# A change to a kernel

A Trainium2 kernel in raw Bass. Each change is traced through the code before it is run; then its result is given, and at the end why.

## The inputs

From the reference program:

~~~python
kernel_name = 'mk_recurrent_d1_jaxref_r2_9564ea'
_drawn_inputs = setup_inputs
def setup_inputs(seed: int=0):
    np.random.seed(seed)
    _w = jnp.asarray
    def _L0_attn_setup():
        import jax, jax.numpy as jnp
        import numpy as np
        D_MODEL = 1024
        N_HEADS = 16
        HEAD_DIM = D_MODEL // N_HEADS
        SCALE = HEAD_DIM ** (-0.5)
        key = jax.random.key(seed)
        ks = jax.random.split(key, 9)
        B, L, D = (4, 2048, D_MODEL)
        s = 1.0 / np.sqrt(D)
        inp = {'x': jax.random.normal(ks[0], (B, L, D), dtype=jnp.float32)}
        inp['Wq'] = jax.random.normal(ks[1], (D, D), dtype=jnp.float32) * s
        inp['bq'] = jnp.zeros((D,), dtype=jnp.float32)
        inp['Wk'] = jax.random.normal(ks[2], (D, D), dtype=jnp.float32) * s
        inp['bk'] = jnp.zeros((D,), dtype=jnp.float32)
        inp['Wv'] = jax.random.normal(ks[3], (D, D), dtype=jnp.float32) * s
        inp['bv'] = jnp.zeros((D,), dtype=jnp.float32)
        inp['Wo'] = jax.random.normal(ks[4], (D, D), dtype=jnp.float32) * s
        inp['bo'] = jnp.zeros((D,), dtype=jnp.float32)
        return inp
    _L0_attn_in = _L0_attn_setup()
    def _L0_ffn_setup():
        import jax, jax.numpy as jnp
        import numpy as np
        E = 8
        K = 2
        CAP = 256
        H = 1024
        F = 4096
        key = jax.random.key(seed)
        ks = jax.random.split(key, 6)
        inp = {'hidden_states': jax.random.normal(ks[0], (2, 512, H), jnp.float32), 'router_w': jax.random.normal(ks[1], (E, H), jnp.float32) * (0.01 / np.sqrt(H)), 'w1': jax.random.normal(ks[2], (F, H), jnp.float32) * (1.0 / np.sqrt(H)), 'b1': jax.random.normal(ks[3], (F,), jnp.float32) * 0.01, 'w2': jax.random.normal(ks[4], (H, F), jnp.float32) * (1.0 / np.sqrt(F)), 'b2': jax.random.normal(ks[5], (H,), jnp.float32) * 0.01}
        return inp
    _L0_ffn_in = _L0_ffn_setup()
    _d = {'L0_attn_x': _L0_attn_in['x'], 'L0_attn_Wq': _L0_attn_in['Wq'], 'L0_attn_bq': _L0_attn_in['bq'], 'L0_attn_Wk': _L0_attn_in['Wk'], 'L0_attn_bk': _L0_attn_in['bk'], 'L0_attn_Wv': _L0_attn_in['Wv'], 'L0_attn_bv': _L0_attn_in['bv'], 'L0_attn_Wo': _L0_attn_in['Wo'], 'L0_attn_bo': _L0_attn_in['bo'], 'L0_ffn_router_w': _L0_ffn_in['router_w'], 'L0_ffn_w1': _L0_ffn_in['w1'], 'L0_ffn_b1': _L0_ffn_in['b1'], 'L0_ffn_w2': _L0_ffn_in['w2'], 'L0_ffn_b2': _L0_ffn_in['b2']}
    _x0 = _d['L0_attn_x']
    _d['L0_attn_x'] = jax.random.normal(jax.random.fold_in(jax.random.key(seed), 1), (4, 1024, 1024), dtype=_x0.dtype)
    del _x0
    return _d
def setup_inputs(seed=0):
    import zlib
    import numpy as np
    out = dict(_drawn_inputs(seed))
    spreads = {'L0_attn_bq': (0.0, 0.432),
     'L0_attn_bk': (0.0, 0.333),
     'L0_attn_bv': (0.0, 0.1),
     'L0_attn_bo': (0.0, 2.0)}
    factors = {'L0_ffn_b1': 8.0, 'L0_ffn_b2': 8.0}
    for name, (base, spread) in spreads.items():
        noise = np.random.default_rng([zlib.crc32(name.encode()), seed]).standard_normal(out[name].shape)
        drawn = base * np.exp(spread * noise) if base else spread * noise
        out[name] = jnp.asarray(drawn.astype(out[name].dtype))
    for name, factor in factors.items():
        out[name] = (out[name] * factor).astype(out[name].dtype)
    return out
~~~

## The kernel

This version passes the check below. Parts that the changes do not touch are left out, as marked.

~~~python
from contextlib import ExitStack
import numpy as np
import concourse.bass as bass
from concourse import mybir
F32 = mybir.dt.float32
F16 = mybir.dt.float16
I32 = mybir.dt.int32
U32 = mybir.dt.uint32
ALU = mybir.AluOpType
ACT = mybir.ActivationFunctionType
AX = mybir.AxisListType
ds = bass.ds
# ... lines 13 to 22 left out
CH = D // P
# ... lines 24 to 65 left out
def build(nc, x, x_t, w_kv, router, w_up, w_down, b_k, b_v, b_q, b_o, b_1, b_2, out):
# ... lines 67 to 77 left out
    with ExitStack() as ctx:
# ... lines 79 to 82 left out
        arena = sb("arena", [P, 33 * 1024], F32)
# ... lines 84 to 180 left out
        before = xnT_f[:, 13568:13568 + P // 2].bitcast(F16)
# ... lines 182 to 229 left out
        wkv_hi, wkv_ready = sem("wkv_hi"), sem("wkv_ready")
# ... lines 231 to 258 left out
        kvq_loaded = [sem(f"kvq_loaded{f}") for f in range(KQ)]
        phi_ready, ctx_ready = sem("phi_ready"), sem("ctx_ready")
        g_sum, g_hi, g_lo = sem("g_sum"), sem("g_hi"), sem("g_lo")
        down_done, down_added = sem("down_done"), sem("down_added")
        row_loaded, s_stored = sem("row_loaded"), sem("s_stored")
        copied = sem("copied")
        gate_ready, fin_ready = sem("gate_ready"), sem("fin_ready")
        fs_loaded = [sem(f"fs_loaded{i}") for i in range(HALF_TILES)]
        fin_stored = [sem(f"fin_stored{i}") for i in range(PAIRS)]
        block = ctx.enter_context(nc.Block())
        INV_XW = 1.0 / (XS * WS)
        INV_XM = 1.0 / (XS * WM)
        ORDER = tuple(range(GROUPS)) + (1, 2, 3, 4, 5, 0) + tuple(range(6, GROUPS))
        AGAIN = GROUPS + 5
        def weights_of(k):
            return 2 * ORDER[k // 2] + k % 2
        def is_attention(n):
            return n % GROUPS >= FFN_GROUPS
        def attention_quad(k):
            return 4 * (k // (2 * GROUPS)) + k % (2 * GROUPS) - 2 * FFN_GROUPS
        def in_line(k):
            return k % 2 == 1 or k // 2 % GROUPS == 0
        def made(k):
            return ("11", "22", "12", "S2", "S1", "S4", "S3") if in_line(k) else DOWN_A_ORDER
        DOWN_A_ORDER = tuple(DOWN_A)
        def made_count(k, name):
            return 7 * k + made(k).index(name) + 1
        def ended_before(k):
            return k - 1 if k % (2 * GROUPS) and (k % 2 == 0 or k % (2 * GROUPS) == 1) else None
        def f_chunk(k, name):
            w = ORDER[k // 2]
            w = w if w < FFN_GROUPS else w - FFN_GROUPS
            return 4 * w + 2 * (name[1] == "2") + k % 2
        def slots(k, name):
            at = (k // (2 * GROUPS)) * 2 * BLOCK + (name[0] == "2") * BLOCK
            return slice(at, at + BLOCK)
        def up_at(a):
            return part(4, 1)[:, 0:BLOCK] if a == US - 1 else up_stage[a % US]
        def split_up(k, j):
            return 7 * (k if k < 2 * GROUPS else 2 * GROUPS + k % 2) + j
        def splits_next(k):
            return k == 0 or k % 2 == 1 and (k < 2 * GROUPS - 1 or k == 2 * AGAIN - 1)
        def splits_under(n):
            return n < GROUPS - 1 or n == AGAIN - 1
        def downs_under(n):
            if n % GROUPS == GROUPS - 2:
                return {3: (0,), 4: (1,), 5: (2,), 6: (3,)}
            return {3: (0,), 5: (1,)}
        def downs_in(k):
            if k == 0:
                return 0, (0, 1)
            if k % 2 and k < 2 * GROUPS:
                return (k - 1) // 2, {2 * GROUPS - 1: (4, 5, 6), 2 * GROUPS - 3: ()}.get(k, (2, 3))
            if k == 2 * GROUPS - 2:
                return k // 2 - 1, (2, 3, 4, 5, 6)
            return k // 2 - 1, (4, 5, 6) if 0 < k < 2 * GROUPS else ()
        def behind_adds(k):
            return {2 * FFN_GROUPS: (6,), 2 * GROUPS - 2: (5, 6), 2 * GROUPS - 1: (5, 6)}.get(k, ())
        X_ORDER = (0, 1, 2, 3, 6, 7, 8, 9, 10, 4, 5, 11, 14, 15, 12, 13) + tuple(range(16, 32))
        VALUES = ("11", "22", "12", "21")
        LAST = STEPS - 1
        def last_at(j, t):
            return 14 * LAST + 14 * (t // 2) + 2 * LAST_ADDS[t // 2].index(j) + t % 2
        LAST_ADDS = ((1, 2, 3, 0, 4, 5, 6), (1, 0, 2, 3, 4, 5, 6))
        LAST_TILES = (0, 1, 4, 5, 2, 3, 6, 7)
        def chain_bank(k):
            return out_bank(k % 2)
        def other_bank(k):
            return out_bank(1 - k % 2)
        P7_BANK, P4_BANK = out_bank(2), out_bank(3)
        DOWN_IN_CHAIN = (False, True, True, True, True, False, False)
        def down_banks(j, h):
            return bank[h if DOWN_IN_CHAIN[j] else 2 + h]
        def quad_before(n):
            return 2 * n + (1 if n % GROUPS == GROUPS - 1 else 2)
        def scores(u):
            return bank[2][:, u * BLOCK:(u + 1) * BLOCK]
        def by_token(u):
            n = (BLOCK // P) * (EXPERTS + 1)
            return bank[0][:, u * BLOCK:u * BLOCK + n].rearrange("p (t e) -> p t e", e=EXPERTS + 1)
# ... lines 339 to 346 stand in the diff
            copy(xT[u][:, s // 2, c, :], both[:, :, 0, :])
            copy(xnT[:, s // 2, c, at], both[:, :, 1, :]).then_inc(signal, 1)
        @block.sync
        def _(sp):
            def load_xt(b, half):
                if b >= 2:
                    sp.wait_ge(scores_done if half else xt_half, b - 1)
                c = slice(CH // 2 * half, CH // 2 * (half + 1))
                sp.dma_start(xt_in[b % 2][:, c, :], x_t[b][:, c, :]).then_inc((xt_late if half else xt_loaded)[b % 2], 16)
            def load_wkv(q):
                if q >= WL:
                    sp.wait_ge(wkv_ready, q - WL + 1)
                sp.dma_start(kv_stage[q], w_kv[q]).then_inc(wkv_loaded[q % WL], 16)
            sp.dma_start(xt_in[0][:, 0:2, :], x_t[0][:, 0:2, :]).then_inc(xt_first, 16)
            sp.dma_start(xt_in[0][:, 2:4, :], x_t[0][:, 2:4, :]).then_inc(xt_loaded[0], 16)
            load_xt(0, 1)
            load_xt(1, 0)
            load_xt(1, 1)
# ... lines 365 to 371 stand in the diff
                        load_wkv(q)
            sp.wait_ge(wkv_ready, SOON + 1)
            sp.dma_start(bk_row, b_k.to_broadcast((P, D))).then_inc(rows_loaded, 16)
            sp.wait_ge(wkv_ready, SOON + 2)
            sp.dma_start(bv_row, b_v.to_broadcast((P, D))).then_inc(v_row_loaded, 16)
            sp.dma_start(bq_c[:, :], b_q).then_inc(biases_loaded, 16)
            sp.dma_start(b1_c[:, :], b_1).then_inc(biases_loaded, 16)
            sp.wait_ge(tables_ready, 2)
            pairs = sp.value_load(loops_i[0:1, 0:1], min_val=2, max_val=TILES // 2)
            sp.wait_ge(tables_ready, 3)
            tails = sp.value_load(loops_i[0:1, 1:2], min_val=1, max_val=SLOT_TILES + 1)
            def tile(t, u):
                sp.wait_ge(kxlo_ready, t + 1)
                apart(sp)
                sp.dma_start(x_in[u], x_tiles[(t + 2) % TILES]).then_inc(kx_loaded[u], 16)
                at = sp.value_load(start_i[0:1, ds(t, 1)], min_val=0, max_val=SLOTS)
                sp.wait_ge(win_ready, t + 2)
                sp.wait_ge(win_stored, 16 * t + 32)
                sp.wait_ge(tail_stored, 16 * tails + 16)
                apart(sp)
                sp.dma_start(win_dram[:, :, ds(at, P)], window[u]).then_inc(win_stored, 16)
            for t in range(2):
                tile(t, t)
            with sp.Fori(1, pairs) as g:
                for u in range(2):
                    tile(2 * g + u, u)
            def load_up_op(a):
                k, j = a // 7 % (2 * GROUPS), a % 7
                name = UP_A[j]
                if a >= US:
                    b = a - US
                    sp.wait_ge(up_w[b % 7], 16 * ((b // 7 if b // 7 < 2 * GROUPS else 2 * AGAIN + b // 7 - 2 * GROUPS) + 1))
                if name[0] == "S":
                    stored(sp, UNITS.index(("up", k, 1)) + 1)
                src = (up_sums if name[0] == "S" else w_up)[k, :, UP_AT[name], :]
                sp.dma_start(up_at(a), src).then_inc(up_loaded[a % US], 16)
            def load_down_op(d):
                n, j = d // 7, d % 7
                name = B_OF[DOWN[j]]
                if d >= DS:
                    sp.wait_ge(down_w[(d - DS) % 7], 16 * ((d - DS) // 7 + 1))
                if name[0] == "T":
                    stored(sp, UNITS.index(("down", n, 3)) + 1)
                src = (down_sums[n] if name[0] == "T" else w_down[n].rearrange("p (b c) n -> p b (c n)", b=4))
                sp.dma_start(down_stage[d % DS], src[:, DOWN_AT[name], :]).then_inc(down_loaded[d % DS], 16)
            def save_up(k, products):
                for j in products:
                    if 7 * k + j + US < 14 * GROUPS:
                        load_up_op(7 * k + j + US)
                    if k > 1:
                        sp.wait_ge(up_w[j], 16 * (k + 1))
                        sp.dma_start(up_dram[k, j], up_ring(j)).then_inc(up_saved[j], 16)
            def save_down(n, products):
                for j in products:
                    if 7 * n + j + DS < 7 * GROUPS:
                        load_down_op(7 * n + j + DS)
                    sp.wait_ge(down_w[j], 16 * (n + 1))
                    sp.dma_start(down_dram[n, j], down_ring[:, j]).then_inc(down_saved[j], 16)
            def load_row(src):
                sp.dma_start(b_row, src.to_broadcast((P, D))).then_inc(row_loaded, 16)
            def load_up(k):
                for j in range(7):
                    sp.wait_ge(up_done, 7 * (k - 1) + j + 1)
                    sp.dma_start(up_ring(j), up_dram[weights_of(k), j]).then_inc(up_w[j], 16)
            def load_down(n):
                for j in range(7):
                    sp.wait_ge(down_done, 28 * (n - 1) + 4 * j + 4)
                    sp.dma_start(down_ring[:, j], down_dram[ORDER[n], j]).then_inc(down_w[j], 16)
            def load_s(half, tiles):
                for i in tiles:
                    sp.dma_start(fs(i, half), s_dram[HALF_TILES * half + i]).then_inc(fs_loaded[i], 16)
            sp.wait_ge(proj_done, 8 * pairs)
            for a in range(US):
                load_up_op(a)
            sp.wait_ge(stage_act, 4 * pairs + 2)
            sp.wait_ge(stage_dve, 6 * pairs + 2)
            for c, at, n in ((0, 0, BLOCK), (4, 0, 2 * BLOCK)):
                for h in (HI, LO):
                    sp.dma_start(xraw_dram[c // 4][:, h, :, 0:n], xnT[:, h, c:c + 4, 2 * BLOCK + at:2 * BLOCK + at + n])\
                      .then_inc(xraw_saved if c else x11_saved, 16)
# ... lines 452 to 546 left out
        def _(pool):
# ... lines 548 to 580 left out
            pool.wait_ge(wkv_ready, 12)
            nc.gpsimd.memset(window[0], 0.0).then_inc(win_ready, 1)
            pool.wait_ge(wkv_ready, 2 * CH)
# ... lines 584 to 690 left out
        def _(act):
# ... lines 692 to 697 left out
            for b, weights in enumerate(WKV_BEHIND):
# ... lines 699 to 706 left out
                for q in weights:
# ... lines 708 to 713 left out
            for q in WKV_LAST:
                high_wkv(q)
            act.wait_ge(wkv_ready, SOON)
# ... lines 717 to 1007 left out
        def _(dve):
# ... lines 1009 to 1059 left out
            def low_wkv(q):
                dve.wait_ge(wkv_hi, q + 1)
                nc.vector.scalar_tensor_tensor(wkv[:, q, LO, :], kv_stage[q], WS, wkv[:, q, HI, :],
                                               ALU.mult, ALU.subtract).then_inc(wkv_ready, 1)
            for b, weights in enumerate(WKV_BEHIND):
# ... lines 1065 to 1088 left out
                for q in weights:
# ... lines 1090 to 1114 left out
            for q in WKV_LAST:
# ... lines 1116 to 1158 left out
            dve.wait_ge(wkv_ready, 2 * CH)
# ... lines 1160 to 1547 left out
                for n in range(n0, n0 + GROUPS):
                    if n < n0 + GROUPS - 1:
                        quad(2 * n + 2)
                        down(n)
                        quad(2 * n + 3)
                    else:
                        last_down(n)
        @block.tensor
        def _(pe):
            mm = nc.tensor.matmul
            def scores_by_expert(u, chunks):
                for c in chunks:
                    g = c % (P // GROUP)
                    ins = mm(scores(u)[g * GROUP:(g + 1) * GROUP, :], rw_f[:, c, :], xt_in[u][:, c, :],
                             start=(c < P // GROUP), stop=(c >= CH - P // GROUP), skip_group_check=True)
                return ins
            def second_half(u, loaded, chunks):
                pe.wait_ge(xt_late[u], 16 * loaded)
                return scores_by_expert(u, chunks)
            def scores_by_token(u, b):
                pe.wait_ge(scores_read, b + 1)
                pe.wait_ge(logits_read, b + 1)
                for t in range(BLOCK // P):
                    ins = mm(by_token(u)[:, t, :], by_expert[u][:, t * P:(t + 1) * P], meet, start=True, stop=True)
                ins.then_inc(logits_done, 1)
            def block_scores(u, b, loaded):
                pe.wait_ge(xt_loaded[u], 16 * loaded)
                scores_by_expert(u, range(CH // 2)).then_inc(xt_half, 1)
                scores_by_token(1 - u, b - 1)
            pe.wait_ge(zeros_ready, 1)
            zeros = nothing.bitcast(F16)
            for _ in range(8):
                mm(out_bank(2), zeros[:, 0:P], zeros, start=True, stop=True)
            pe.wait_ge(zeros_ready, 2)
            pe.wait_ge(pool_consts, 1)
            pe.wait_ge(xt_first, 16)
            scores_by_expert(0, range(CH // 4))
            pe.wait_ge(xt_loaded[0], 16)
            scores_by_expert(0, range(CH // 4, CH // 2)).then_inc(xt_half, 1)
            pe.wait_ge(pool_consts, 2)
            pe.wait_ge(zeros_ready, 3)
            mm(bank[3][:, 0:EXPERTS], ones_f, rw_chunks[:, :, 0], start=True, stop=True).then_inc(sums_w_done, 1)
            second_half(0, 1, range(CH // 2, CH)).then_inc(scores_done, 1)
            pe.wait_ge(zeros_ready, 4)
            with pe.Fori(0, TOKEN_BLOCKS // 2 - 1) as g:
                for u in (1, 0):
                    block_scores(u, 2 * g + 2 - u, g + 2 - u)
                    second_half(u, g + 2 - u, range(CH // 2, CH)).then_inc(scores_done, 1)
            block_scores(1, TOKEN_BLOCKS - 1, TOKEN_BLOCKS // 2)
            second_half(1, TOKEN_BLOCKS // 2, range(CH // 2, CH - 2))
            pe.wait_ge(const_ready, 1)
            for h in (HI, LO):
                pe.wait_ge(kxlo_ready if h else kxhi_ready, 1)
                for c in range(CH):
                    ins = mm(TRANSPOSED[h][:, c * P:(c + 1) * P], x_hl[0][:, h, c * P:(c + 1) * P], ident[:, :],
                             start=True, stop=True)
                ins.then_inc(stage_done, 1)
            scores_by_expert(1, range(CH - 2, CH)).then_inc(scores_done, 1)
            def project_chunks(u, n, chunks):
                e = slice((n % 2) * BLOCK, (n % 2 + 1) * BLOCK)
                for c in chunks:
                    for i, (a, b) in enumerate(PASSES):
                        ins = mm(out_bank(n), xT[u][:, a, c, :], wkv[:, (n // 2) * CH + c, b, e],
                                 start=(c == 0 and i == 0), stop=(c == CH - 1 and i == 2), skip_group_check=True)
                return ins
            pe.wait_ge(stage_act, 1)
            pe.wait_ge(wkv_ready, CH)
            pe.wait_ge(logits_read, TOKEN_BLOCKS + 1)
            project_chunks(0, 0, range(2))
            scores_by_token(1, TOKEN_BLOCKS - 1)
            project_chunks(0, 0, range(2, CH)).then_inc(proj_done, 1)
            pe.wait_ge(chosen_ready, TOKEN_BLOCKS)
            picks = chosen[:, :, :, :].rearrange("p k e t -> p (k e t)")
            pe.wait_ge(scores_read, TOKEN_BLOCKS)
            mm(out_bank(4), before[:, :], picks, start=True, stop=True)
            mm(out_bank(5), ones[:, :], picks, start=True, stop=True).then_inc(places_ready, 1)
            pe.wait_ge(logits_read, TOKEN_BLOCKS + 2)
            project_chunks(0, 1, range(CH)).then_inc(proj_done, 1)
            pe.wait_ge(wkv_ready, CH + CH // 2)
            project_chunks(0, 2, range(CH // 2))
# ... lines 1628 to 1634 stand in the diff
            def select_x(u, s, pair):
                for c in range(4):
                    cc = 4 * (s % 2) + c
                    ins = mm(bank[pair][:, c * 2 * P:(c + 1) * 2 * P], x_hl[u][:, s // 2, cc * P:(cc + 1) * P],
                             select[u][:, :, :].rearrange("p w t -> p (w t)"), start=True, stop=True)
                ins.then_inc(stage_done, 1)
            pe.wait_ge(select_ready, 1)
            for h in (HI, LO):
                for c in range(CH):
                    ins = mm(KEPT[h][:, c * P:(c + 1) * P], x_hl[0][:, h, c * P:(c + 1) * P], select[0][:, 1, :],
                             start=True, stop=True)
                ins.then_inc(stage_done, 2 if h == LO else 1)
            def project(u, t, n):
                pe.wait_ge(proj_read, 4 * t + n + 1)
                project_chunks(u, n, range(CH)).then_inc(proj_done, 1)
            def sum_kv(u, par, n):
                for c in range(CH):
                    for h in (HI, LO):
                        ins = mm(bank[2 + u][:, c * P:(c + 1) * P], kv_hl[:, h, c * P:(c + 1) * P], upto[par][:, :],
                                 start=(h == HI), stop=(h == LO))
                ins.then_inc(stage_done, 1)
            project_chunks(0, 3, range(0, 3))
            pe.wait_ge(stage_act, 2)
            pe.wait_ge(select_ready, 2)
            pe.wait_ge(kxlo_ready, 2)
            select_x(1, 0, 3)
            select_x(1, 1, 2)
            project_chunks(0, 3, range(3, 5))
            pe.wait_ge(stage_act, 3)
            select_x(1, 2, 3)
            project_chunks(0, 3, range(5, 6))
            pe.wait_ge(stage_dve, 4)
            select_x(1, 3, 2)
            project_chunks(0, 3, range(6, CH)).then_inc(proj_done, 1)
            def tile(t, u):
                pe.wait_ge(stage_act, 2 * t + 2)
                pe.wait_ge(stage_dve, 3 * t + 2)
                project(u, t, 0)
                pe.wait_ge(kvlo_ready, 2 * t + 2)
                sum_kv(u, 1 - u, 5 * t + 4)
                pe.wait_ge(kxlo_ready, t + 2)
                for s in range(4):
                    if s == 1:
                        project(u, t, 1)
                        pe.wait_ge(stage_dve, 3 * t + 3)
                    if s == 2:
                        pe.wait_ge(stage_act, 2 * t + 3)
                    if s == 3:
                        project(u, t, 2)
                        pe.wait_ge(stage_dve, 3 * t + 4)
                    select_x(1 - u, s, 2 + (u + 1 + s) % 2)
                project(u, t, 3)
            pe.wait_ge(stage_act, 4)
            pe.wait_ge(stage_dve, 5)
            project(1, 1, 0)
            project(1, 1, 1)
            pe.wait_ge(kvlo_ready, 4)
            sum_kv(1, 0, 9)
            project(1, 1, 2)
            pe.wait_ge(kxlo_ready, 3)
            select_x(0, 0, 2)
            pe.wait_ge(stage_dve, 6)
            select_x(0, 1, 3)
            pe.wait_ge(proj_read, 8)
            project_chunks(1, 3, range(CH // 2))
            pe.wait_ge(stage_act, 5)
            select_x(0, 2, 2)
            pe.wait_ge(stage_dve, 7)
            select_x(0, 3, 3)
            project_chunks(1, 3, range(CH // 2, CH)).then_inc(proj_done, 1)
            pe.wait_ge(tables_ready, 2)
            pairs = pe.value_load(loops_i[0:1, 0:1], min_val=2, max_val=TILES // 2)
            with pe.Fori(1, pairs) as g:
                for u in range(2):
                    tile(2 * g + u, u)
            def x_sum_product(i):
                half, s, c, b = 1 - i // 16, i % 16 // 8, i % 8 // 2, i % 2
                if i >= 8:
                    pe.wait_ge(xsum_lo, X_ORDER.index(i - 8) + 1)
                terms = (((("12", 1), ("11", 0)), (("22", 1), ("12", 0))),
# ... lines 1715 to 1867 left out
~~~

## The check

Each version is built for the chip and then run in the instruction-level simulator with its race detector on. The run must end, and the outputs must be finite and agree with the reference within bounds. A version can fail by a data race, a semaphore race, a deadlock, NaN or inf, wrong values, a read of memory that it has not written, or a refusal by the build. The simulator fills memory that was never written with NaN and refuses most reads of bytes that still belong to an earlier tile.

## Change 1, to the kernel above

~~~diff
--- before.py
+++ after.py
@@ -339,8 +339,8 @@
         TRANSPOSED, KEPT = (bank[1], bank[3]), (bank[2], bank[3])
         def all_chunks(pair):
             return pair[:, :].rearrange("p (c t) -> p c t", c=CH)
-        WKV_BEHIND = ((), (), (0,), (1, 2), (3, 4), (5, 6, 7, 8), (9, 10), (11, 12, 13))
-        WKV_LAST = (14, 15)
+        WKV_BEHIND = ((), (), (0,), (1,), (2, 3), (4, 5), (6, 7), (8, 9, 10, 11))
+        WKV_LAST = (12, 13, 14, 15)
         def read_selected(copy, u, s, pair, at, signal):
             c = slice(4 * (s % 2), 4 * (s % 2) + 4)
             both = bank[pair][:, :].rearrange("p (c w t) -> p c w t", c=4, w=2)
@@ -365,7 +365,7 @@
             for u in range(2):
                 sp.dma_start(x_in[u], x_tiles[u]).then_inc(kx_loaded[u], 16)
             load_wkv(0)
-            for b, weights in ((2, (1, 2)), (3, (3, 4)), (4, (5, 6)), (5, (7, 8)), (6, (9,)), (7, (10, 11, 12, 13, 14, 15))):
+            for b, weights in ((2, (1,)), (3, (2, 3)), (4, (4, 5)), (5, (6, 7)), (6, ()), (7, tuple(range(8, 2 * CH)))):
                 for half in range(2):
                     load_xt(b, half)
                     for q in weights[half::2] if b < TOKEN_BLOCKS - 1 else weights * half:
@@ -1628,7 +1628,7 @@
             pe.wait_ge(kept_ready, 1)
             mm(out_bank(6)[:, 0:TILES], before[:, :], kept_h[:, :], start=True, stop=True)
             mm(out_bank(7)[:, 0:TILES], ones[:, :], kept_h[:, :], start=True, stop=True).then_inc(ranks_ready, 1)
-            pe.wait_ge(wkv_ready, WKV_LAST[0])
+            pe.wait_ge(wkv_ready, 2 * CH - 2)
             project_chunks(0, 2, range(CH // 2, CH - 2))
             pe.wait_ge(wkv_ready, 2 * CH)
             project_chunks(0, 2, range(CH - 2, CH)).then_inc(proj_done, 1)
~~~

### Trace

1. Hunks.
   - Hunk 1: `WKV_BEHIND` gives blocks 2 to 7 the weights (0), (1), (2,3), (4,5), (6,7), (8..11). `WKV_LAST` grows from (14,15) to (12..15). This touches `kv_stage`, `wkv`, `wkv_hi` and `wkv_ready` on ACT and DVE.
   - Hunk 2: SP issues load 1 at b=2, loads 2,3 at b=3, 4,5 at b=4, 6,7 at b=5, none at b=6, and 8..15 at b=7.
   - Hunk 3: the PE wait `WKV_LAST[0]` (14 before) becomes `2 * CH - 2`.

2. Coverage. With CH = 8, the flattened lists give 0, 1, 2,3, 4,5, 6,7, 8..11, then 12..15. Each q occurs once and in ascending order. `wkv_ready` is incremented at the end of `low_wkv(q)`, so value v still means weights 0..v-1 are split. Every wait by value, such as `pool.wait_ge(wkv_ready, 12)` and the `SOON` ones, keeps its meaning.

3. Load order. `weights[half::2]` for (1,) gives 1 in half 0 and nothing in half 1; (2,3) gives 2, then 3; () gives nothing. At b=7, `weights * half` is empty in half 0 and 8..15 in half 1. `load_wkv(0)` precedes. All 16 are loaded in ascending order, so `wkv_loaded[q % WL]` counts as before.

4. Is a stage slot overwritten early? `load_wkv` waits `wkv_ready >= q - WL + 1`, which means weight q-WL has been split by DVE. DVE follows `wkv_hi`, so ACT's read of that weight is finished too. Each weight is loaded into its own `kv_stage[q]`, so no race arises on the slots; the guard, which does not depend on the batch, covers the reuse of `wkv_loaded[q % WL]`.

5. Can SP stall the x blocks? Before `load_xt(7, 1)` the highest weight is 7, which needs `wkv_ready >= 8 - WL`. The old list reached weight 9 there. Block 5 consumes 4 and 5, issued at b=4; block 6 consumes 6 and 7, issued at b=5; block 7 consumes 8..11, issued after the last x half. Each load is issued before or with its consuming block, and no x load sits behind loads 8..15. WL is not printed; for WL of 4 or more, load 15 needs at most 12, which block 7 supplies.

6. PE's wait `wkv_ready, CH` stands before `scores_by_token(1, TOKEN_BLOCKS - 1)`. Could DVE need that product before giving 8? The lists through block 6 hold exactly 0..7, so 8 is reached without block 7's weights. The margin falls from 11 to 8, and 8 suffices.

7. PE's next wait is `CH + CH // 2` = 12, ahead of `kept_ready` and `ranks_ready`. Weights 8..11 belong to block 7, so 12 is reached before any `WKV_LAST` weight. Should DVE produce `kept_ready` before its `WKV_LAST` loop, the wait still closes. The split at 12 fits exactly.

8. Hunk 3: left at `WKV_LAST[0]`, the wait would have been 12. `project_chunks(0, 2, range(4, 6))` reads `wkv[:, 8 + c]`, that is 12 and 13, and needs 14. The new `2 * CH - 2` = 14 is that value. The final wait of 16 covers 14 and 15. No matmul reads an unsplit weight.

9. Could 14 be unreachable there? By then PE has issued the `places_ready` and `ranks_ready` products, so a DVE wait on either ahead of `WKV_LAST` can be met.

10. ACT executes `high_wkv` for 12..15 and then `act.wait_ge(wkv_ready, SOON)`. Should `stage_act` 1 come only after this, PE would hold block 7's token scores on it. A `SOON` of 13 or 14 could then close a cycle if DVE splits 12..15 only after those scores: the old order offered 14 before the last loop, the new one 12. The values of `SOON` and the place of `stage_act` are in lines left out. With `SOON` at most 8 there is no such cycle. The printed lines show none.

11. SP's `SOON + 1` and `SOON + 2` waits come after all loads and need at most 16; DVE reaches 16 without anything SP issues later on the printed lines.

12. Weighing: order, counts and operands are preserved, and the one wait tied to the tuple was restated. The riskiest read is PE's of weights 12 and 13, closed by `pe.wait_ge(wkv_ready, 2 * CH - 2)`. The remaining doubt is a hang through `SOON`. A pass is forecast.

Verdict before the run: it passes the check (chance of passing: 75 in 100).

### Result

The version passed the check. It also gave the right result on a Trainium2 chip.

## Why change 1 passed

A near version failed with a data race:

~~~text
RaceCondition: Single-core race (core 0)
READ(arena) without proper synchronization with prior op WRITE(arena) which is Activation instruction #26, but this READ is only synchronized with Activation instructions through #25.
Prior Instruction I-3274 : ACT Activation wait:S[wkv_loaded3]>=32 out=[dt.float16@arena_set+24576:[[67584, 128], [1, 1024]]] in=[dt.float32@arena_set+27648:[[33792, 128], [1, 1024]], 0, 256, 0] func=ActivationFunctionType.Copy  update:S[wkv_hi]++1
[cut]
~~~

From that version to this one:

~~~diff
--- before.py
+++ after.py
@@ -1629,5 +1629,5 @@
             mm(out_bank(6)[:, 0:TILES], before[:, :], kept_h[:, :], start=True, stop=True)
             mm(out_bank(7)[:, 0:TILES], ones[:, :], kept_h[:, :], start=True, stop=True).then_inc(ranks_ready, 1)
-            pe.wait_ge(wkv_ready, WKV_LAST[0])
+            pe.wait_ge(wkv_ready, 2 * CH - 2)
             project_chunks(0, 2, range(CH // 2, CH - 2))
             pe.wait_ge(wkv_ready, 2 * CH)
~~~

The easiest break was the tensor engine's wait before `project_chunks(0, 2, range(CH // 2, CH - 2))`. Those matmuls read `wkv[:, (n // 2) * CH + c, ...]` with n = 2 and c = 4, 5, so weights 12 and 13. `low_wkv(q)` raises `wkv_ready` once per weight in ascending order, so 14 is needed. `pe.wait_ge(wkv_ready, 2 * CH - 2)` asks for exactly that.

The near version kept `WKV_LAST[0]`. That was 14 under the old tuple and protected the reads there; the new tuple makes it 12, which vouches only for weights 0 to 11. The message names ACT I-3274 writing fp16 at 24576 and incrementing `wkv_hi`. With 2048 fp16 per weight, and `wkv` taken to start at offset 0, that is the high half of weight 12. Its wait, `wkv_loaded3` at 32, fits that semaphore's second use with `WL` = 9 (inferred). The reader is unnamed; it is likely the tensor engine's first matmul of that call.

The rule comes from the code's count and the message. The Trainium skill's architecture overview adds that engines run in parallel and are ordered only by semaphores.

The trace in hindsight. The forecast was right. Step 8 decided it: it recounted 14 for weights 12 and 13 and noted that the old expression would have become 12, the fault that the near run shows. Steps 9 and 10 rested on left-out lines: the place of DVE's waits, the value of `SOON` and the point where `stage_act` is raised. Step 11's bound of 16 also assumed `SOON` of at most 14. The passing run settles that none of these hangs this version. Step 5's condition of `WL` at 4 or more is met if `WL` is 9, as the message's offsets suggest; load 15 then needs `wkv_ready` at 7.

To carry over. When a tuple that schedules work is redrawn, find every wait that takes its threshold from that tuple and recount it against the highest index that the following reads use.
